# A change to a kernel

A Trainium2 kernel in raw Bass. Each change is traced through the code before it is run; then its result is given, and at the end why.

## The inputs

The reference program's inputs, by name, type and shape:

~~~text
x: float32 [4, 384, 48, 48]
L0_conv_conv_w: float32 [384, 1, 7, 7]
L0_conv_bn_gamma: float32 [384]
L0_conv_bn_beta: float32 [384]
L0_conv_bn_mean: float32 [384]
L0_conv_bn_var: float32 [384]
L0_conv_ln_gamma: float32 [384]
L0_conv_ln_beta: float32 [384]
L0_conv_qkv_w: float32 [1152, 384]
L0_conv_qkv_b: float32 [1152]
L0_conv_proj_w: float32 [384, 384]
L0_conv_proj_b: float32 [384]
L1_conv_dw_w: float32 [384, 1, 7, 7]
L1_conv_dw_b: float32 [384]
L1_conv_ln_g: float32 [384]
L1_conv_ln_b: float32 [384]
L1_conv_w1: float32 [384, 1536]
L1_conv_b1: float32 [1536]
L1_conv_grn_g: float32 [1536]
L1_conv_grn_b: float32 [1536]
L1_conv_w2: float32 [1536, 384]
L1_conv_b2: float32 [384]
~~~

## The kernel

This version passes the check below. Parts that the changes do not touch are left out, as marked.

~~~python
from contextlib import ExitStack
from itertools import product
import numpy as np
import concourse.bass as bass
from concourse import mybir
from concourse.alu_op_type import AluOpType as ALU
F32 = mybir.dt.float32
F32R = mybir.dt.float32r
ACT = mybir.ActivationFunctionType
AX = mybir.AxisListType
B, C, H, W = 4, 384, 48, 48
N = H * W
P = 128
CT = C // P
HEADS, HD = 8, 48
CHUNK = 384
NCH = N // CHUNK
FH = 4 * C
FT = FH // P
PR, PW = 8, 4
PS = PR * PW
PC = P // PS
PG = C // PC
RB, WB = H // PR, W // PW
RUN = RB * WB
TALL = (RB + 1) * WB
TAPS = 6 * PS
KS = 7
LATE = KS // 2
HALF_S = PS // 2
# ... lines 31 to 34 left out
def f32(ap):
    return ap.bitcast(F32)
# ... lines 37 to 51 left out
def half_pieces(n):
    return ((HALF_S, PS, WB),) if n % 2 else ((0, EARLY_S, 0), (EARLY_S, HALF_S, WB))
def at_least(eng, sem, count):
    if not isinstance(count, int) or count > 0:
        eng.wait_ge(sem, count)
class SplitWeights:
    PIECE = 1152
    def __init__(self, nc, held, staged, tag, *sources):
# ... lines 60 to 63 left out
        self.raw = [staged.enter_context(nc.sbuf_tensor(f"{tag}_raw{n}", [P, w], F32)) for n, w in enumerate(widths)]
# ... lines 65 to 68 left out
    def load(self, sp):
        for raw, src in zip(self.raw, self.sources):
            sp.dma_start(raw[:], src).then_inc(self.arrived, 16)
    def round(self, act, i):
        n, cut = self.cuts[i]
        if i == 0:
            act.wait_ge(self.arrived, 16 * len(self.sources))
        act.activation(self.hi[n][:, cut], self.raw[n][:, cut], ACT.Copy).then_inc(self.rounded, 1)
    def low(self, dve, i):
        n, cut = self.cuts[i]
        dve.wait_ge(self.rounded, i + 1)
        dve.tensor_tensor(self.lo[n][:, cut], self.raw[n][:, cut], f32(self.hi[n][:, cut]), ALU.subtract).then_inc(self.ready, 1)
def conv_stage(nc, tag, src, taps, affine, dst, beside, nb=B):
    BESIDE_AT = {8 * (i + 1): i for i in range(len(beside.cuts))}
    assert max(BESIDE_AT) < PG
    with ExitStack() as ctx:
        def sb(name, shape, dt=F32):
            return ctx.enter_context(nc.sbuf_tensor(f"{tag}_{name}", shape, dt))
        def psum(name, shape):
# ... lines 88 to 94 stand in the diff
        x_hi = sb("x_hi", [P, 3, WB + 2, RB + 2, nb], F32R)
        x_lo = sb("x_lo", [P, 3, WB + 2, RB + 2, nb], F32R)
        par = sb("par", [P, affine.shape[1], PG])
        scale, shift = sb("scale", [P, PG]), sb("shift", [P, PG])
        tmp = sb("tmp", [P, 3, PG])
        eps_bn = sb("eps_bn", [P, 1])
        res = sb("res", [P, 3, nb, RB + 1, WB])
        acc = psum("acc", [P, 3, 512])
        x_in = [sem(f"x_in{k}") for k in range(3)]
        tap_in = [sem(f"tap_in{k}") for k in range(3)]
        stored = [sem(f"stored{k}") for k in range(3)]
        par_in, zeroed, bn_sd, bn_dve = sem("par_in"), sem("zeroed"), sem("bn_sd"), sem("bn_dve")
        raw_zeroed = sem("raw_zeroed")
        x_hi_made, x_lo_made = sem("x_hi_made"), sem("x_lo_made")
        band_hi_made, band_lo_made = sem("band_hi_made"), sem("band_lo_made")
        conv_done, res_made = sem("conv_done"), sem("res_made")
        src_v = (src.rearrange("(g c) s b n -> g (c s) b n", c=PC) if len(src.shape) == 4 else
                 src.rearrange("b (g c) (s n) -> g (c s) b n", c=PC, s=PS))
        dst_v = dst.rearrange("(g c) s b n -> g (c s) (b n)", c=PC)
# ... lines 114 to 118 left out
        def inner(t, k):
            return t[:, k, 1:WB + 1, 1:RB + 1, :]
        def within(g):
            return g < PG
        def uses(g, k):
            return (g - k) // 3
        block = ctx.enter_context(nc.Block())
        @block.sync
        def _(sp):
            def load(g):
                k, use = g % 3, g // 3
                at_least(sp, x_lo_made, g - 2)
                sp.dma_start(x_raw[:, k].rearrange("p b r w -> p b (r w)"), src_v[g]).then_inc(x_in[k], 16)
                at_least(sp, band_lo_made, g - 2)
                if g < 3:
# ... lines 134 to 140 stand in the diff
            load(2)
            beside.load(sp)
            for g in range(3, PG):
                load(g)
            for k in range(3):
                sp.wait_ge(stored[k], PG // 3 * 16)
        @block.scalar
        def _(act):
# ... lines 149 to 155 stand in the diff
                act.activation(res[:, k].rearrange("p b r w -> p w r b"), acc[:, k, 0:nb * (RB + 1) * WB].rearrange(
                    "p (w r b) -> p w r b", r=RB + 1, b=nb), ACT.Identity,
                               scale=scale[:, bass.ds(g, 1)], bias=shift[:, bass.ds(g, 1)]).then_inc(res_made, 1)
            def store(g, k):
                act.wait_ge(res_made, g + 1)
                act.dma_start(dst_v[g], res[:, k].rearrange("p b r w -> p (b r w)")).then_inc(stored[k], 16)
            def body(g, k):
                if within(g + 1):
                    band(g + 1, (k + 1) % 3)
                if not isinstance(g, int) or g >= 2:
                    store(g - 2, (k + 1) % 3)
                act.wait_ge(x_in[k], uses(g, k) * 16 + 16)
                at_least(act, conv_done, g - 2)
                act.activation(inner(x_hi, k), x_raw[:, k].rearrange("p b r w -> p w r b"), ACT.Copy).then_inc(x_hi_made, 1)
                if g >= 1:
                    finish(g - 1, (k + 2) % 3)
                if g in BESIDE_AT:
                    beside.round(act, BESIDE_AT[g])
            band(0, 0)
            act.wait_ge(par_in, 16)
            act.wait_ge(zeroed, 2)
            if batch_norm:
                act.activation(tmp[:, 0], par[:, 3], ACT.Sqrt, bias=eps_bn[:, 0:1]).then_inc(bn_sd, 1)
            act.wait_ge(bn_dve, steps_bn)
            groups(act, body)
            finish(PG - 1, (PG - 1) % 3)
            for g in (PG - 2, PG - 1):
                store(g, g % 3)
        @block.vector
        def _(dve):
# ... lines 186 to 192 stand in the diff
                dve.tensor_tensor(inner(x_lo, k), x_raw[:, k].rearrange("p b r w -> p w r b"), f32(inner(x_hi, k)),
                                  ALU.subtract).then_inc(x_lo_made, 1)
                if within(g + 1):
                    band(g + 1, (k + 1) % 3)
                if g - 1 in BESIDE_AT:
                    beside.low(dve, BESIDE_AT[g - 1])
            dve.memset(eps_bn[:], 1e-5)
            dve.memset(f32(x_hi[:]), 0.0).then_inc(zeroed, 1)
            dve.memset(f32(x_lo[:]), 0.0).then_inc(zeroed, 1)
            dve.wait_ge(par_in, 16)
            if batch_norm:
                dve.wait_ge(bn_sd, 1)
                dve.reciprocal(tmp[:, 1], tmp[:, 0]).then_inc(bn_dve, 1)
                dve.wait_ge(bn_dve, 1)
                dve.tensor_tensor(scale[:], par[:, 0], tmp[:, 1], ALU.mult).then_inc(bn_dve, 1)
# ... lines 208 to 210 left out
                dve.tensor_tensor(shift[:], par[:, 1], tmp[:, 2], ALU.subtract).then_inc(bn_dve, 1)
# ... lines 212 to 218 left out
        def _(pool):
            for k in range(3):
                pool.memset(band_raw[:, k], 0.0).then_inc(raw_zeroed, 1)
                pool.wait_ge(raw_zeroed, k + 1)
        @block.tensor
        def _(pe):
            def body(g, k):
                pe.wait_ge(band_hi_made, g + 1)
                pe.wait_ge(x_lo_made, g + 1)
                at_least(pe, res_made, g - 2)
                for j, (mat, x) in enumerate(((band_hi, x_hi), (band_hi, x_lo), (band_lo, x_hi))):
                    if j == 2:
                        pe.wait_ge(band_lo_made, g + 1)
                    for o in range(2):
                        for e in range(3):
                            last = pe.matmul(acc[:, k, 0:nb * (RB + 1) * WB],
# ... lines 235 to 239 left out
def qkv_stage(nc, ident, x, local, ln_g, ln_b, w, qb, kb, q_outs, k_outs, v_out, nb=B):
    S = nb * NCH
    NT = CHUNK // P
    OUTS = NT + 2 * CT
    with ExitStack() as ctx:
        def sb(name, shape, dt=F32):
            return ctx.enter_context(nc.sbuf_tensor(f"n_{name}", shape, dt))
        def psum(name, shape):
            return ctx.enter_context(nc.psum_tensor(f"n_{name}", shape, F32))
        def sem(name):
            return ctx.enter_context(nc.semaphore(f"n_{name}"))
# ... lines 251 to 261 left out
        full = sb("full", [P, 2, CT, CHUNK])
# ... lines 263 to 280 left out
        normed, full_made, hi_made, lo_made = sem("normed"), sem("full_made"), sem("hi_made"), sem("lo_made")
# ... lines 282 to 300 left out
        def _(sp):
# ... lines 302 to 316 left out
            for it in range(S + 3):
# ... lines 318 to 321 left out
                if it % 3 == 1 and it // 3 + 1 < 2 * nb:
# ... lines 323 to 340 left out
        def _(dve):
# ... lines 342 to 357 left out
            def normal(which, j, t):
                dve.tensor_scalar(nrm[:, which, j % 2, t], ps_tok[:, t, 0:C], mv[:, t, 0:1], rstd[:, t:t + 1],
                                  ALU.subtract, ALU.mult).then_inc(normed, 1)
            def v_low(s, j, t):
# ... lines 362 to 364 left out
                dve.tensor_tensor(f32r(v[:, j % 2, t, :, 1, :]), slot(j, t).rearrange("p (h d) -> p h d", d=HD),
                                  v[:, j % 2, t, :, 0, :], ALU.subtract).then_inc(out_taken, 1)
            def k_low(s, j, t):
# ... lines 368 to 370 left out
                dve.scalar_tensor_tensor(out=k_lo[:, j % 2, t], in0=slot(j, NT + t), scalar=qk_bias[:, 1, t:t + 1],
                                         in1=f32(k_hi[:, j % 2, t]), op0=ALU.add, op1=ALU.subtract).then_inc(out_taken, 1)
# ... lines 373 to 411 left out
        def _(act):
# ... lines 413 to 421 left out
            def v_high(s, j, t):
# ... lines 423 to 425 left out
                act.activation(f32r(v[:, j % 2, t, :, 0, :]), slot(j, t).rearrange("p (h d) -> p h d", d=HD),
                               ACT.Copy).then_inc(v_hi_made, 1)
# ... lines 428 to 432 left out
            def high(n, m, t):
                act.wait_ge(full_made, n * CT + t + 1)
                act.activation(hi[:, m, t], full[:, m, t], ACT.Copy).then_inc(hi_made, 1)
            def body(it, j):
# ... lines 437 to 446 left out
                if turns:
                    at_least(act, lo_made, (n - 1) * CT)
                    at_least(act, out_done, (n - 1) * OUTS)
                    for t in range(CT):
                        affine(full[:, m, t], n * 2, t).then_inc(full_made, 1)
# ... lines 452 to 468 left out
                if ends:
                    at_least(act, q_stored, (s - 1) * 32)
                    for t in range(CT):
                        act.wait_ge(out_taken, s * OUTS + NT + CT + t + 1)
                        act.activation(q_hi[:, k, t], q_full[:, k, t], ACT.Copy).then_inc(q_hi_made, 1)
            chunks(act, body)
        @block.gpsimd
        def _(pool):
            def body(it, j):
                s, n = it - 2, it - 1
                k, m = j % 2, (j + 1) % 2
                if earlier(it, 1):
                    at_least(pool, out_done, (n - 1) * OUTS)
                    for t in range(CT):
                        pool.wait_ge(hi_made, n * CT + t + 1)
                        pool.tensor_tensor(lo[:, m, t], full[:, m, t], f32(hi[:, m, t]), ALU.subtract).then_inc(lo_made, 1)
                if earlier(it, 2):
                    at_least(pool, q_stored, (s - 1) * 32)
                    for t in range(CT):
                        pool.wait_ge(q_hi_made, s * CT + t + 1)
                        pool.tensor_tensor(q_lo[:, k, t], q_full[:, k, t], f32(q_hi[:, k, t]), ALU.subtract).then_inc(q_lo_made, 1)
            chunks(pool, body)
        @block.tensor
        def _(pe):
# ... lines 493 to 523 left out
            def body(it, j):
# ... lines 525 to 543 left out
                if earlier(it, 1):
                    pe.wait_ge(full_made, n * CT + CT)
# ... lines 546 to 549 left out
def attend_stage(nc, ident, q_in, k_in, v_in, out, nb=B):
    NHEAD = nb * HEADS
    KT = N // P
    PAIRS = KT // 2
    STEPS = NCH * PAIRS
    LAG = 4
# ... lines 556 to 559 left out
    assert UNITS == STEPS and (2 * STEPS) % SLOTS == 0
# ... lines 561 to 569 left out
    AHEAD = STEPS - MAX_FROM
    assert (NHEAD - 2) % TURN == 0 and TURN % 2 == 0
    HALF = STEPS // 2
    COMB_AT = {PAIRS * c + PAIRS - 1 + LAG + 2: c for c in range(NCH)}
    LO_DVE = [n for n in range(STEPS) if n % 2 == 1]
    ON_DVE = {n: i for i, n in enumerate(LO_DVE)}
    ON_POOL = {n: i for i, n in enumerate(n for n in range(STEPS) if n not in ON_DVE)}
    with ExitStack() as ctx:
        def sb(name, shape, dt=F32):
            return ctx.enter_context(nc.sbuf_tensor(f"a_{name}", shape, dt))
        def psum(name, shape):
            return ctx.enter_context(nc.psum_tensor(f"a_{name}", shape, F32))
        def sem(name):
            return ctx.enter_context(nc.semaphore(f"a_{name}"))
# ... lines 584 to 621 left out
        def slot(par, n):
            return (par * STEPS + n) % SLOTS
        def back(h, n, d):
            return (h, n - d) if n >= d else (h - 1, n - d + STEPS)
        def bodies(body, eng):
            body(-1, 1, main=False, prev=False, nxt=True)
            body(0, 0, main=True, prev=False, nxt=True)
            with eng.Fori(0, (NHEAD - 2) // TURN) as i:
                for j in range(1, TURN + 1):
                    body(i * TURN + j, j % 2, main=True, prev=True, nxt=True)
            body(NHEAD - 1, 1, main=True, prev=True, nxt=False)
            body(NHEAD, 0, main=False, prev=True, nxt=False)
# ... lines 634 to 637 left out
        def max_unit(h, par, n, main, nxt):
            if n >= MAX_FROM and nxt:
                return h + 1, 1 - par, n - MAX_FROM
            if n < MAX_FROM and main:
                return h, par, n + STEPS - MAX_FROM
# ... lines 643 to 645 left out
        def _(sp):
            def load(g):
                b, h = g // HEADS, g % HEADS
                sp.wait_ge(q_k_hi_in, g * 64)
                at_least(sp, s_done, (g - 1) * STEPS)
# ... lines 651 to 661 left out
                at_least(sp, o_done, (g - 1) * STEPS)
# ... lines 663 to 691 left out
        def _(pool):
# ... lines 693 to 703 left out
            def body(h, par, main, prev, nxt):
                for n in range(STEPS):
                    if main and n in ON_POOL:
                        pool.wait_ge(e_hi_made, h * STEPS + n + 1)
                        at_least(pool, o_done, h * STEPS + n - SLOTS + 1)
                        e = slot(par, n)
                        pool.tensor_tensor(e_lo[:, e], e_full[:, e], f32(e_hi[:, e]), ALU.subtract).then_inc(lo_pool, 1)
            bodies(body, pool)
        @block.scalar
        def _(act):
            def hi_of(h, par, n):
                act.wait_ge(e_made, h * STEPS + n + 1)
                at_least(act, o_done, h * STEPS + n - SLOTS + 1)
                act.activation(e_hi[:, slot(par, n)], e_full[:, slot(par, n)], ACT.Copy).then_inc(e_hi_made, 1)
            def take_out(h, c):
                act.wait_ge(o_done, h * STEPS + PAIRS * (c + 1))
                at_least(act, comb_done, h * NCH + c - 1)
                act.activation(o_t[:, c % 2], ps_o[0:ROW + 1, 0:CHUNK], ACT.Copy).then_inc(o_out, 1)
            def row_of_maxima(h, par, half):
                act.wait_ge(row_turned, h * 2 + half + 1)
                at_least(act, row_in[half], h * 16)
                act.activation(f32r(mx_row[:, half]), ps_x[0:HQ, 0:P], ACT.Copy, scale=-1.0).then_inc(row_out, 1)
# ... lines 726 to 730 left out
            def body(h, par, main, prev, nxt):
                for n in range(STEPS):
                    c, r = divmod(n - LAG - 1, PAIRS)
                    if main and n >= LAG + PAIRS and r == PAIRS - 1:
                        take_out(h, c)
                    if prev and n == LAG:
                        take_out(h - 1, NCH - 1)
                    if main:
                        act.wait_ge(s_done, h * STEPS + n + 1)
                        p_h, p_n = back(h, n, SLOTS)
                        if prev or n >= SLOTS:
# ... lines 742 to 746 left out
                    if n == 0 and prev:
                        hi_of(h - 1, 1 - par, STEPS - 1)
                    if nxt and n == FOLD_0_AT + TURN_LAG:
                        row_of_maxima(h + 1, 1 - par, 0)
                    if main and n == FOLD_1_AT + TURN_LAG:
# ... lines 752 to 754 left out
        def _(dve):
# ... lines 756 to 760 left out
            def lo_of(h, par, n):
                dve.wait_ge(e_hi_made, h * STEPS + n + 1)
                at_least(dve, o_done, h * STEPS + n - SLOTS + 1)
                e = slot(par, n)
                dve.tensor_tensor(e_lo[:, e], e_full[:, e], f32(e_hi[:, e]), ALU.subtract).then_inc(lo_dve, 1)
# ... lines 766 to 787 left out
            def body(h, par, main, prev, nxt):
                for n in range(STEPS):
                    unit = max_unit(h, par, n, main, nxt)
                    if unit is not None:
                        maxima(*unit)
                    if prev and n < 2 and n - 2 + STEPS in ON_DVE:
                        lo_of(h - 1, 1 - par, n - 2 + STEPS)
                    if main and n >= 2 and n - 2 in ON_DVE:
                        lo_of(h, par, n - 2)
                    if main and n in COMB_AT:
                        normalise(h, COMB_AT[n])
                    if prev and n + STEPS in COMB_AT:
                        normalise(h - 1, COMB_AT[n + STEPS])
                    if nxt and n == FOLD_0_AT:
                        fold(h + 1, 1 - par, 0)
                    if main and n == FOLD_1_AT:
# ... lines 804 to 806 left out
        def _(pe):
# ... lines 808 to 827 left out
            def scores(h, par, n):
# ... lines 829 to 834 left out
                at_least(pe, e_made, h * STEPS + n - 1)
# ... lines 836 to 844 left out
            def products(h, par, n):
                c, r = divmod(n, PAIRS)
                if n == 0:
                    pe.wait_ge(v_in_sem, (h + 1) * 16)
                if r == 0:
                    at_least(pe, o_out, h * NCH + c)
                pe.wait_ge(e_hi_made, h * STEPS + n + 1)
                wait_lo(pe, h, n)
                for j, part in enumerate((e_hi, e_lo)):
                    for t in range(2):
                        last = pe.matmul(ps_o[0:ROW + 1, 0:CHUNK], v[:, par, 2 * r + t, 0:ROW + 1], part[:, slot(par, n), t],
                                         start=r == 0 and j == 0 and t == 0, stop=r == PAIRS - 1 and j == 1 and t == 1)
                last.then_inc(o_done, 1)
            def combine(h, c):
                take_ps_x(o_made, h * NCH + c + 1)
                pe.wait_ge(o_out, h * NCH + c + 1)
                for t in range(3):
                    last = pe.matmul(ps_x[:, t * (HD + 1):(t + 1) * (HD + 1)], o_t[:, c % 2, t * P:(t + 1) * P],
                                     comb[:], start=True, stop=True)
                last.then_inc(comb_done, 1)
            def turn(h, par, half):
                take_ps_x(row_out, h * 2 + half + 1)
                pe.wait_ge(mx_fin, h * 2 + half + 1)
                pe.transpose(ps_x[0:HQ, 0:P], mx[:, par, half * HQ:(half + 1) * HQ], ident[:]).then_inc(row_turned, 1)
            def body(h, par, main, prev, nxt):
# ... lines 870 to 875 stand in the diff
                    if unit is not None:
                        maxima(*unit)
                    if main and n in COMB_AT:
                        combine(h, COMB_AT[n])
                    if prev and n + STEPS in COMB_AT:
                        combine(h - 1, COMB_AT[n + STEPS])
                    if nxt and n == FOLD_0_AT + TURN_LAG:
# ... lines 883 to 892 stand in the diff
    T3 = CHUNK // P
    with ExitStack() as ctx:
        def sb(name, shape, dt=F32):
            return ctx.enter_context(nc.sbuf_tensor(f"p_{name}", shape, dt))
        def psum(name, shape):
            return ctx.enter_context(nc.psum_tensor(f"p_{name}", shape, F32))
        def sem(name):
            return ctx.enter_context(nc.semaphore(f"p_{name}"))
        w_hi, w_lo = (part[2][:].rearrange("p (t n) -> p t n", t=CT) for part in (w.hi, w.lo))
        vb = sb("vb", [P, CT])
        pb = sb("pb", [P, CT])
        o_tok = sb("o_tok", [P, 2, T3, C])
        res = sb("res", [P, 3, CT, CHUNK])
        o_hi = sb("o_hi", [P, 2, CT, CHUNK], F32R)
# ... lines 907 to 911 left out
        hi_made, lo_made, y_done, y_made, stored = (sem("hi_made"), sem("lo_made"), sem("y_done"), sem("y_made"),
# ... lines 913 to 918 left out
        def _(sp):
            sp.dma_start(vb[:], v_bias.rearrange("(t p) -> p t", p=P), allow_slow_non_contiguous=True).then_inc(par_in, 16)
            sp.dma_start(pb[:], p_bias.rearrange("(t p) -> p t", p=P), allow_slow_non_contiguous=True).then_inc(par_in, 16)
            for it in range(S + 2):
                if it < S:
# ... lines 924 to 927 left out
                    at_least(sp, y_made, (it - 2) * CT)
                    sp.dma_start(res[:, it % 3], x_v[it // NCH, :, :, (it % NCH) * CHUNK:(it % NCH + 1) * CHUNK]).then_inc(res_in, 16)
                if it >= 2:
                    s = it - 2
                    at_least(sp, stored, s * 16)
                    sp.wait_ge(y_made, s * CT + CT)
# ... lines 934 to 945 left out
        def _(dve):
            dve.wait_ge(par_in, 32)
            for it in range(S + 1):
                if it < S:
                    for t in range(CT):
                        dve.wait_ge(hi_made, it * CT + t + 1)
                        dve.scalar_tensor_tensor(out=o_lo[:, it % 2, t], in0=ps_t[:, t, 0:CHUNK], scalar=vb[:, t:t + 1],
                                                 in1=f32(o_hi[:, it % 2, t]), op0=ALU.add,
                                                 op1=ALU.subtract).then_inc(lo_made, 1)
                if it >= 1:
# ... lines 956 to 958 left out
                    for t in range(CT):
                        dve.wait_ge(y_done, s * CT + t + 1)
                        dve.scalar_tensor_tensor(out=yt[:, s % 2, t], in0=ps_y[:, t, 0:CHUNK], scalar=pb[:, t:t + 1],
                                                 in1=res[:, s % 3, t], op0=ALU.add, op1=ALU.add).then_inc(y_made, 1)
        @block.tensor
        def _(pe):
# ... lines 965 to 972 left out
            def mul(s, k):
                pe.wait_ge(lo_made, (s + 1) * CT)
                for m in range(CT):
                    at_least(pe, y_made, (s - 1) * CT + m + 1)
# ... lines 977 to 986 left out
def mlp_stage(nc, ident, ones, src, ln_g, ln_b, w, b1, grn_g, grn_b, b2, y, out, nb=B):
    with ExitStack() as ctx:
        def sb(name, shape, dt=F32):
            return ctx.enter_context(nc.sbuf_tensor(f"m_{name}", shape, dt))
        def psum(name, shape):
            return ctx.enter_context(nc.psum_tensor(f"m_{name}", shape, F32))
        def sem(name):
            return ctx.enter_context(nc.semaphore(f"m_{name}"))
        NF = NCH * FT
        NC3 = NCH * CT
        w1_hi, w1_lo = (part[0][:].rearrange("p (t n) -> p t n", t=CT) for part in (w.hi, w.lo))
        w2_hi, w2_lo = (part[1][:].rearrange("p (t n) -> p t n", t=FT) for part in (w.hi, w.lo))
        hid = sb("hid", [P, FT, N])
        io = sb("io", [P, CT, CHUNK])
        full = sb("full", [P, CT, CHUNK])
        x_hi, x_lo = sb("x_hi", [P, CT, CHUNK], F32R), sb("x_lo", [P, CT, CHUNK], F32R)
        h_hi, h_lo = sb("h_hi", [P, 2, CHUNK], F32R), sb("h_lo", [P, 2, CHUNK], F32R)
        junk = sb("junk", [P, CHUNK])
        par = sb("par", [P, 3, FT])
        bias2, gam, bet = sb("bias2", [P, CT]), sb("gam", [P, CT]), sb("bet", [P, CT])
        sq = sb("sq", [P, FT, NCH])
        tot, gx, nx, gn, scale = (sb(n, [P, FT]) for n in ("tot", "gx", "nx", "gn", "scale"))
        mean = sb("mean", [P, 3])
        NT = CHUNK // P
        st, mv, sd, rstd, eps = sb("st", [P, NT, 6]), sb("mv", [P, NT, 2]), sb("sd", [P, NT]), sb("rstd", [P, NT]), sb("eps", [P, 1])
        ps_h, ps_y, ps_ln = psum("ps_h", [P, 3, 512]), psum("ps_y", [P, CT, 512]), psum("ps_ln", [P, 2, 512])
        ps_sum = ps_ln[:, 1, 0:FT]
# ... lines 1014 to 1020 stand in the diff
        h_used, y_done, y_made, stored = sem("h_used"), sem("y_done"), sem("y_made"), sem("stored")
        USES = FT - 1
        TOK_AT, SD_AT, NORMAL_AT = 2, 2, 3
        CH_AT = {7: 0, 8: 1, 9: 2}
        X_AT = {2: 0, 3: 1, 4: 2}
        NEXT_LN, NEXT_X = 3, 4
        NEXT_STATS, NEXT_SD, NEXT_NORMAL = {2: 0, 3: 1, 4: 2}, 5, {6: 0, 7: 1, 8: 2}
        NEXT_CH = {9: 0, 10: 1, 11: 2}
        def slot_used(eng, b, n):
            c, f = divmod(n - 2, FT)
            if n < 2:
                at_least(eng, y_done, b * NC3)
            elif f == FT - 1:
                eng.wait_ge(y_done, (b * NCH + c + 1) * CT)
# ... lines 1035 to 1037 left out
        def pieces(c):
            found, at = [], c * CHUNK
            while at < (c + 1) * CHUNK:
                s, r = divmod(at, RUN)
                shift = 0 if s < EARLY_S else WB
                if r or (s + 1) * RUN > (c + 1) * CHUNK:
                    upto = min((s + 1) * RUN, (c + 1) * CHUNK)
                    found.append((at - c * CHUNK, s, s + 1, shift + r, shift + r + upto - at))
                else:
                    last = min((c + 1) * CHUNK // RUN, EARLY_S if s < EARLY_S else PS)
                    upto = last * RUN
                    found.append((at - c * CHUNK, s, last, shift, shift + RUN))
                at = upto
            return found
        PIECES = [len(pieces(c)) * CT * 16 for c in range(NCH)]
        def landed(u):
# ... lines 1054 to 1062 stand in the diff
            at = max(u % NCH, 1) * CHUNK
            return hid[:, CT:2 * CT, at:at + CHUNK]
        block = ctx.enter_context(nc.Block())
        @block.sync
        def _(sp):
            def raw(u):
# ... lines 1069 to 1075 stand in the diff
                        sp.dma_start(raw_of(u)[:, t, at:at + (s1 - s0) * (n1 - n0)].rearrange("p (s n) -> p s n", n=n1 - n0),
                                     src[t * P:(t + 1) * P, s0:s1, b, n0:n1]).then_inc(raw_in, 16)
            def results(b):
                for c in range(NCH):
                    if c == 0:
                        sp.wait_ge(to_tok, (b + 1) * NC3)
                    at_least(sp, stored, (b * NCH + c) * 16)
                    sp.dma_start(io[:], y_v[b, c]).then_inc(res_in, 16)
                    sp.wait_ge(y_made, b * NC3 + (c + 1) * CT)
                    sp.dma_start(out_v[b, c], io[:]).then_inc(stored, 16)
# ... lines 1086 to 1091 stand in the diff
            for i, v in enumerate((b1, grn_g, grn_b)):
# ... lines 1093 to 1100 stand in the diff
            sp.wait_ge(stored, nb * NCH * 16)
        @block.scalar
        def _(act):
            def affine(u, t):
                act.wait_ge(to_ch, u * 3 + t + 1)
                if t == 0:
                    at_least(act, x_lo_made, u * CT)
                act.activation(full[:, t], ps_ln[:, (t + 1) % 2, 0:CHUNK], ACT.Identity, scale=gam[:, t:t + 1],
                               bias=bet[:, t:t + 1]).then_inc(full_made, 1)
            def deviation(u):
                act.wait_ge(stats, (u + 1) * 2 * NT)
                act.activation(sd[:], mv[:, :, 1], ACT.Sqrt, bias=eps[:, 0:1]).then_inc(sd_made, 1)
# ... lines 1113 to 1127 stand in the diff
                        if c + 1 < NCH and f == SD_AT:
                            deviation(u + 1)
                        if c + 1 < NCH and f in CH_AT:
                            affine(u + 1, CH_AT[f])
            def down(b):
                act.wait_ge(tot_made, b + 1)
                act.activation(gx[:], tot[:], ACT.Sqrt).then_inc(gx_made, 1)
                for n in range(NF):
                    c, f = divmod(n, FT)
                    act.wait_ge(scaled, b * NF + n + 1)
                    slot_used(act, b, n)
                    act.activation(h_hi[:, n % 2], hid[:, f, c * CHUNK:(c + 1) * CHUNK], ACT.Copy).then_inc(h_hi_made, 1)
                    if b + 1 < nb and c == NEXT_LN and f == NEXT_SD:
# ... lines 1141 to 1154 stand in the diff
                down(b)
        @block.vector
        def _(dve):
            def statistics(u, t):
                dve.wait_ge(to_tok, u * 3 + t + 1)
                dve.bn_stats(st[:, t], tok_of(u)[:, t, 0:C]).then_inc(stats, 1)
            def moments(u):
                dve.wait_ge(stats, u * 2 * NT + NT)
                for t in range(NT):
                    dve.bn_aggr(mv[:, t], st[:, t]).then_inc(stats, 1)
            def inverse(u):
                dve.wait_ge(sd_made, u + 1)
                dve.reciprocal(rstd[:], sd[:]).then_inc(rs_made, 1)
                at_least(dve, to_ch, u * 3)
                dve.wait_ge(rs_made, u + 1)
# ... lines 1170 to 1178 stand in the diff
                dve.tensor_reduce(tot[:], sq[:], AX.X, ALU.add).then_inc(tot_made, 1)
                dve.wait_ge(gsum_done, b + 1)
                dve.tensor_reduce(mean[:, 0:1], ps_sum, AX.X, ALU.add).then_inc(grn_step, 1)
                at = b * GRN
                dve.wait_ge(grn_step, at + 1)
                dve.tensor_scalar(mean[:, 1:2], mean[:, 0:1], 1.0 / FH, 1e-6, ALU.mult, ALU.add).then_inc(grn_step, 1)
                dve.wait_ge(grn_step, at + 2)
                dve.reciprocal(mean[:, 2:3], mean[:, 1:2]).then_inc(grn_step, 1)
                dve.wait_ge(grn_step, at + 3)
                dve.tensor_scalar(nx[:], gx[:], mean[:, 2:3], None, ALU.mult).then_inc(grn_step, 1)
                dve.wait_ge(grn_step, at + 4)
                dve.tensor_tensor(gn[:], nx[:], par[:, 1], ALU.mult).then_inc(grn_step, 1)
                dve.wait_ge(grn_step, at + 5)
                dve.tensor_scalar(scale[:], gn[:], 1.0, None, ALU.add).then_inc(grn_step, 1)
# ... lines 1193 to 1201 stand in the diff
                            for t in range(NT):
                                statistics(u + 1, t)
                            moments(u + 1)
                        if c + 1 < NCH and f == NORMAL_AT:
# ... lines 1206 to 1214 stand in the diff
                dve.wait_ge(res_in, (b * NCH + c + 1) * 16)
                for t in range(CT):
                    dve.wait_ge(y_done, (b * NCH + c) * CT + t + 1)
                    dve.scalar_tensor_tensor(out=io[:, t], in0=ps_y[:, t, 0:CHUNK], scalar=bias2[:, t:t + 1],
                                             in1=io[:, t], op0=ALU.add, op1=ALU.add).then_inc(y_made, 1)
            def affine(b, n):
                c, f = divmod(n, FT)
                part = hid[:, f, c * CHUNK:(c + 1) * CHUNK]
                dve.tensor_scalar(part, part, scale[:, f:f + 1], par[:, 2, f:f + 1], ALU.mult, ALU.add).then_inc(scaled, 1)
            def down(b):
                grn(b)
                dve.wait_ge(grn_step, (b + 1) * GRN)
                affine(b, 0)
                for c in range(NCH):
                    ahead = (b + 1) * NCH if b + 1 < nb else None
                    for f in range(FT):
                        n = c * FT + f
                        if n + 1 < NF:
                            affine(b, n + 1)
                        dve.wait_ge(h_hi_made, b * NF + n + 1)
                        slot_used(dve, b, n)
                        dve.tensor_tensor(h_lo[:, n % 2], hid[:, f, c * CHUNK:(c + 1) * CHUNK], f32(h_hi[:, n % 2]),
                                          ALU.subtract).then_inc(h_lo_made, 1)
                        if f == 0 and c > 0:
                            sums(b, c - 1)
                        if ahead is not None and c == NEXT_LN:
                            if f in NEXT_STATS:
                                statistics(ahead, NEXT_STATS[f])
                                if NEXT_STATS[f] == NT - 1:
                                    moments(ahead)
                            if f in NEXT_NORMAL:
                                if NEXT_NORMAL[f] == 0:
# ... lines 1247 to 1252 stand in the diff
            for t in range(NT):
                statistics(0, t)
            moments(0)
            inverse(0)
# ... lines 1257 to 1262 stand in the diff
                up(b)
                down(b)
        @block.tensor
        def _(pe):
            def tokens(u):
                pe.wait_ge(raw_in, landed(u))
                for t in range(NT):
                    for c in range(CT):
                        last = pe.transpose(tok_of(u)[:, t, c * P:(c + 1) * P], raw_of(u)[:, c, t * P:(t + 1) * P], ident[:])
                    last.then_inc(to_tok, 1)
            def channels(u, c):
                pe.wait_ge(normed, u * 3 + 3)
                at_least(pe, full_made, u * 3 + c - 1)
                for t in range(3):
                    last = pe.transpose(ps_ln[:, (c + 1) % 2, t * P:(t + 1) * P], nrm_of(u)[:, t, c * P:(c + 1) * P], ident[:])
                last.then_inc(to_ch, 1)
            def up(b, c):
                u = b * NCH + c
                for f in range(FT):
                    n = c * FT + f
                    if c + 1 < NCH and f == TOK_AT:
                        tokens(u + 1)
                    if c + 1 < NCH and f in CH_AT:
                        channels(u + 1, CH_AT[f])
# ... lines 1287 to 1294 stand in the diff
                            last.then_inc(x_free, 1)
                    last.then_inc(h_done, 1)
            def down(b, c):
                for f in range(FT):
                    n = c * FT + f
                    if b + 1 < nb and c == NEXT_LN and f == TOK_AT:
                        tokens((b + 1) * NCH)
                    if b + 1 < nb and c == NEXT_LN and f in NEXT_CH:
                        channels((b + 1) * NCH, NEXT_CH[f])
                    pe.wait_ge(h_hi_made, b * NF + n + 1)
                    pe.wait_ge(h_lo_made, b * NF + n + 1)
                    for m in range(CT):
                        if f == 0:
                            at_least(pe, y_made, (b * NCH + c - 1) * CT + m + 1)
                        for j, (wp, hp) in enumerate(((w2_hi, h_hi), (w2_hi, h_lo), (w2_lo, h_hi))):
                            last = pe.matmul(ps_y[:, m, 0:CHUNK], wp[:, f, m * P:(m + 1) * P], hp[:, n % 2],
                                             start=f == 0 and j == 0, stop=f == FT - 1 and j == 2)
                        if f == FT - 1:
                            last.then_inc(y_done, 1)
                    if f < FT - 1:
# ... lines 1315 to 1319 left out
            for b in range(nb):
# ... lines 1321 to 1324 left out
                pe.wait_ge(full_made, (b + 1) * NC3)
# ... lines 1326 to 1328 left out
def build(nc, a, out):
# ... lines 1330 to 1333 left out
    local, local1 = scratch("local", (C, PS, B, TALL)), scratch("local1", (C, PS, B, TALL))
# ... lines 1335 to 1349 left out
def kernel(**inputs):
# ... lines 1351 to 1355 left out
    def by_group(table):
        return np.broadcast_to(table.reshape(-1, PG, PC).transpose(2, 0, 1)[:, None], (PC, PS, table.shape[0], PG)).reshape(P, -1, PG)
    def padded(taps):
        out = np.zeros((PG, PC, PR, PW, 2, 3, PR, PW), np.float32)
        taps = taps.reshape(PG, PC, KS, KS)
        for hi, wi, o, e, row, col in product(range(PR), range(PW), range(2), range(3), range(PR), range(PW)):
            down = PR * (1 - o) + hi - (row + PR - LATE) % PR
            right = PW * (1 - e) + wi - col + LATE
            if 0 <= down < KS and 0 <= right < KS:
                out[:, :, hi, wi, o, e, row, col] = taps[:, :, down, right]
# ... lines 1366 to 1369 left out
    arrays = {
        "x": x.transpose(0, 1, 3, 5, 2, 4).reshape(B, C, N),
        "x_conv": x.transpose(1, 3, 5, 0, 2, 4).reshape(C, PS, B, RUN),
# ... lines 1373 to 1392 left out
~~~

## The check

Each version is built for the chip and then run in the instruction-level simulator with its race detector on. The run must end, and the outputs must be finite and agree with the reference within bounds. A version can fail by a data race, a semaphore race, a deadlock, NaN or inf, wrong values, a read of memory that it has not written, or a refusal by the build. The simulator fills memory that was never written with NaN and refuses most reads of bytes that still belong to an earlier tile. The race detector takes semaphore waits and drains, with what follows from them, as order. Queue order serves between TensorE's matmuls and transposes, except in the row-tile case below; on another engine it does not order a compute instruction's write after an earlier compute instruction's read, whatever the distance. It also counts as data races, when nothing orders them, two engines on one PSUM bank and 32-partition quadrant, reads included; two matmuls from different row tiles of one tiling mode into one bank and quadrant; and two Pool instructions in which different Q7 cores both read or both write the same 16 partitions, the cores being counted from each operand's start partition. A wait on an engine's compute instruction covers its earlier compute instructions. Most reads of SBUF or PSUM bytes last written under another tensor's name are refused, padding included.

## Change 1, to the kernel above

~~~diff
--- before.py
+++ after.py
@@ -88,7 +88,7 @@
             return ctx.enter_context(nc.psum_tensor(f"{tag}_{name}", shape, F32))
         def sem(name):
             return ctx.enter_context(nc.semaphore(f"{tag}_{name}"))
-        band_raw = sb("band_raw", [P, 3, 6, PC, PS])
+        band_raw = sb("band_raw", [P, 3, PC, 6, PS])
         band_hi = sb("band_hi", [P, 3, 6, PC, PS], F32R)
         band_lo = sb("band_lo", [P, 3, 6, PC, PS], F32R)
         x_raw = sb("x_raw", [P, 3, nb, RB, WB])
@@ -134,7 +134,7 @@
                     sp.wait_ge(raw_zeroed, g + 1)
                 for c in range(PC):
                     rows = slice(c * PS, (c + 1) * PS)
-                    sp.dma_start(band_raw[rows, k, :, c, :], taps[g, rows].rearrange("p (o s) -> p o s", s=PS)).then_inc(tap_in[k], 16)
+                    sp.dma_start(band_raw[rows, k, c].rearrange("p o s -> p (o s)"), taps[g, rows]).then_inc(tap_in[k], 16)
             load(0)
             sp.dma_start(par[:], affine).then_inc(par_in, 16)
             load(1)
@@ -149,7 +149,7 @@
             def band(g, k):
                 act.wait_ge(tap_in[k], (uses(g, k) + 1) * PC * 16)
                 at_least(act, conv_done, g - 2)
-                act.activation(band_hi[:, k], band_raw[:, k], ACT.Copy).then_inc(band_hi_made, 1)
+                act.activation(band_hi[:, k], band_raw[:, k].rearrange("p c o s -> p o c s"), ACT.Copy).then_inc(band_hi_made, 1)
             def finish(g, k):
                 act.wait_ge(conv_done, g + 1)
                 at_least(act, stored[k], uses(g, k) * 16)
@@ -186,7 +186,7 @@
             def band(g, k):
                 dve.wait_ge(band_hi_made, g + 1)
                 at_least(dve, conv_done, g - 2)
-                dve.tensor_tensor(band_lo[:, k], band_raw[:, k], f32(band_hi[:, k]), ALU.subtract).then_inc(band_lo_made, 1)
+                dve.tensor_tensor(band_lo[:, k], band_raw[:, k].rearrange("p c o s -> p o c s"), f32(band_hi[:, k]), ALU.subtract).then_inc(band_lo_made, 1)
             def body(g, k):
                 at_least(dve, conv_done, g - 2)
                 dve.wait_ge(x_hi_made, g + 1)
@@ -870,6 +870,10 @@
                 if prev:
                     free[0] = (o_made, (h - 1) * NCH + NCH - 1)
                 for n in range(STEPS):
+                    if prev and n < LAG:
+                        products(h - 1, 1 - par, n - LAG + STEPS)
+                    if main and n >= LAG:
+                        products(h, par, n - LAG)
                     if main:
                         scores(h, par, n)
                     unit = max_unit(h, par, n, main, nxt)
@@ -883,10 +887,6 @@
                         turn(h + 1, 1 - par, 0)
                     if main and n == FOLD_1_AT + TURN_LAG:
                         turn(h, par, 1)
-                    if prev and n < LAG:
-                        products(h - 1, 1 - par, n - LAG + STEPS)
-                    if main and n >= LAG:
-                        products(h, par, n - LAG)
             bodies(body, pe)
 def project_stage(nc, ident, o, w, v_bias, p_bias, x, y, nb=B):
     S = nb * NCH
@@ -1014,7 +1014,7 @@
         par_in, raw_in, res_in = sem("par_in"), sem("raw_in"), sem("res_in")
         to_tok, stats, sd_made, rs_made, normed, to_ch, full_made, eps_made = (sem(n) for n in (
             "to_tok", "stats", "sd_made", "rs_made", "normed", "to_ch", "full_made", "eps_made"))
-        x_free, x_hi_made, x_lo_made = sem("x_free"), sem("x_hi_made"), sem("x_lo_made")
+        x_free, x_hi_made, x_mid_made, x_lo_made = sem("x_free"), sem("x_hi_made"), sem("x_mid_made"), sem("x_lo_made")
         h_done, h_made, sq_made = sem("h_done"), sem("h_made"), sem("sq_made")
         tot_made, gx_made, gsum_done, grn_step = sem("tot_made"), sem("gx_made"), sem("gsum_done"), sem("grn_step")
         scaled, h_hi_made, h_lo_made = sem("scaled"), sem("h_hi_made"), sem("h_lo_made")
@@ -1054,9 +1054,9 @@
             return u // NCH * sum(PIECES) + sum(PIECES[:u % NCH + 1])
         y_v = y.rearrange("b (t p) (s n) -> b s p t n", p=P, n=CHUNK)
         out_v = out.rearrange("b (t p) (s n) -> b s p t n", p=P, n=CHUNK)
-        first_raw = hid[:, 0:CT, CHUNK:2 * CHUNK]
+        early_raw = [hid[:, 0:CT, (c + 1) * CHUNK:(c + 2) * CHUNK] for c in range(2)]
         def raw_of(u):
-            return io if u % NCH else first_raw
+            return io if u % NCH > 1 else early_raw[u % NCH]
         def tok_of(u):
             return ps_h if u and u % NCH == 0 else ps_y
         def nrm_of(u):
@@ -1069,7 +1069,7 @@
                 b, c = divmod(u, NCH)
                 if c:
                     sp.wait_ge(to_tok, u * 3)
-                if c == 1:
+                if c == 2:
                     at_least(sp, stored, b * NCH * 16)
                 for at, s0, s1, n0, n1 in pieces(c):
                     for t in range(CT):
@@ -1086,6 +1086,8 @@
                     if c == 1 and b + 1 < nb:
                         sp.wait_ge(h_lo_made, b * NF + 2 * FT)
                         raw((b + 1) * NCH)
+                    if c == NEXT_X and b + 1 < nb:
+                        raw((b + 1) * NCH + 1)
             raw(0)
             for part, v in ((gam, ln_g), (bet, ln_b), (bias2, b2)):
                 sp.dma_start(part[:], v.rearrange("(t p) -> p t", p=P), allow_slow_non_contiguous=True).then_inc(par_in, 16)
@@ -1093,8 +1095,6 @@
                 sp.dma_start(par[:, i], v.rearrange("(t p) -> p t", p=P), allow_slow_non_contiguous=True).then_inc(par_in, 16)
             raw(1)
             for b in range(nb):
-                if b:
-                    raw(b * NCH + 1)
                 for c in range(2, NCH):
                     raw(b * NCH + c)
                 results(b)
@@ -1113,15 +1113,17 @@
             def x_high(u, t):
                 act.wait_ge(full_made, u * 3 + t + 1)
                 act.activation(x_hi[:, t], full[:, t], ACT.Copy).then_inc(x_hi_made, 1)
+            def x_highs(u):
+                at_least(act, x_free, u)
+                for t in (0, 2):
+                    x_high(u, t)
             def up(b):
                 for c in range(NCH):
                     u = b * NCH + c
-                    if c:
-                        act.wait_ge(x_free, u)
-                        for t in range(CT):
-                            x_high(u, t)
                     for f in range(FT):
                         n = c * FT + f
+                        if c + 1 < NCH and f == FT - 1:
+                            x_highs(u + 1)
                         act.wait_ge(h_done, b * NF + n + 1)
                         act.activation(hid[:, f, c * CHUNK:(c + 1) * CHUNK], ps_h[:, f % 3, 0:CHUNK], ACT.Gelu,
                                        bias=par[:, 0, f:f + 1]).then_inc(h_made, 1)
@@ -1141,14 +1143,14 @@
                         deviation((b + 1) * NCH)
                     if b + 1 < nb and c == NEXT_LN and f in NEXT_CH:
                         affine((b + 1) * NCH, NEXT_CH[f])
-                    if b + 1 < nb and c == NEXT_X and f in X_AT:
+                    if b + 1 < nb and c == NEXT_X and f in X_AT and X_AT[f] != 1:
                         x_high((b + 1) * NCH, X_AT[f])
             act.wait_ge(eps_made, 1)
             deviation(0)
             act.wait_ge(par_in, 96)
             for t in range(CT):
                 affine(0, t)
-            for t in range(CT):
+            for t in (0, 2):
                 x_high(0, t)
             for b in range(nb):
                 up(b)
@@ -1170,9 +1172,17 @@
             def normal(u, t):
                 dve.tensor_scalar(nrm_of(u)[:, t], tok_of(u)[:, t, 0:C], mv[:, t, 0:1], rstd[:, t:t + 1],
                                   ALU.subtract, ALU.mult).then_inc(normed, 1)
+            def x_mid(u):
+                at_least(dve, x_free, u)
+                dve.wait_ge(full_made, u * 3 + 2)
+                dve.tensor_copy(x_hi[:, 1], full[:, 1]).then_inc(x_mid_made, 1)
             def x_low(u, t):
-                dve.wait_ge(x_hi_made, u * CT + t + 1)
-                at_least(dve, h_done, u * FT)
+                if t == 0:
+                    at_least(dve, h_done, u * FT)
+                if t == 1:
+                    dve.wait_ge(x_mid_made, u + 1)
+                else:
+                    dve.wait_ge(x_hi_made, u * 2 + t // 2 + 1)
                 dve.tensor_tensor(x_lo[:, t], full[:, t], f32(x_hi[:, t]), ALU.subtract).then_inc(x_lo_made, 1)
             def grn(b):
                 dve.wait_ge(sq_made, (b + 1) * NF)
@@ -1193,9 +1203,6 @@
             def up(b):
                 for c in range(NCH):
                     u = b * NCH + c
-                    if c:
-                        for t in range(CT):
-                            x_low(u, t)
                     for f in range(FT):
                         n = c * FT + f
                         if c + 1 < NCH and f == TOK_AT:
@@ -1206,9 +1213,14 @@
                             inverse(u + 1)
                             for t in range(NT):
                                 normal(u + 1, t)
+                        if c + 1 < NCH and f == FT - 1:
+                            x_mid(u + 1)
                         dve.wait_ge(h_made, b * NF + n + 1)
                         at_least(dve, sq_made, b * NF + n)
                         part = hid[:, f, c * CHUNK:(c + 1) * CHUNK]
+                        if c + 1 < NCH and f == FT - 1:
+                            for t in range(CT):
+                                x_low(u + 1, t)
                         dve.tensor_tensor_reduce(junk[:], part, part, 1.0, 0.0, ALU.mult, ALU.add,
                                                  sq[:, f, c:c + 1]).then_inc(sq_made, 1)
             def sums(b, c):
@@ -1247,6 +1259,8 @@
                                     inverse(ahead)
                                 normal(ahead, NEXT_NORMAL[f])
                         if ahead is not None and c == NEXT_X and f in X_AT:
+                            if X_AT[f] == 0:
+                                x_mid(ahead)
                             x_low(ahead, X_AT[f])
                 sums(b, NCH - 1)
             dve.memset(eps[:], 1e-6).then_inc(eps_made, 1)
@@ -1257,6 +1271,7 @@
             for t in range(NT):
                 normal(0, t)
             dve.wait_ge(par_in, 96)
+            x_mid(0)
             for t in range(CT):
                 x_low(0, t)
             for b in range(nb):
@@ -1287,8 +1302,13 @@
                     at_least(pe, h_made, b * NF + n - 2)
                     for j, (wp, xp) in enumerate(((w1_hi, x_hi), (w1_lo, x_hi), (w1_hi, x_lo))):
                         for t in range(CT):
-                            if f == 0 and j != 1:
-                                pe.wait_ge(x_lo_made if j else x_hi_made, u * CT + t + 1)
+                            if f == 0 and j == 2:
+                                pe.wait_ge(x_lo_made, u * CT + t + 1)
+                            if f == 0 and j == 0:
+                                if t == 1:
+                                    pe.wait_ge(x_mid_made, u + 1)
+                                else:
+                                    pe.wait_ge(x_hi_made, u * 2 + t // 2 + 1)
                             last = pe.matmul(ps_h[:, f % 3, 0:CHUNK], wp[:, t, f * P:(f + 1) * P], xp[:, t],
                                              start=j == 0 and t == 0, stop=j == 2 and t == CT - 1)
                         if f == FT - 1 and j == 1:
~~~

### Trace

1. The diff in order.
 - conv: `band_raw` goes from `[P, 3, 6, PC, PS]` to `[P, 3, PC, 6, PS]`; the tap DMA writes `band_raw[rows, k, c]`; the ACT and DVE `band` reads use a "p c o s -> p o c s" view.
 - attend, PE body: `products` moves from the end of step n to before `scores`.
 - mlp: new semaphore `x_mid_made`.
 - mlp: `early_raw` gives units with u % 6 of 0 and 1 a place in `hid`; `io` serves units 2 to 5. The `stored` wait moves from c == 1 to c == 2, and raw((b+1)*6+1) is issued inside `results(b)` at c == 4.
 - mlp ACT: `x_highs` makes parts 0 and 2 at f == FT-1. DVE: `x_mid` makes part 1, and `x_low` moves to the end of the previous unit. The PE waits follow.

2. Band layout. PC = 128/32 = 4 and TAPS = 192. Each DMA writes 32 rows × 192 contiguous elements from `taps[g, rows]`, also [32, 192]. Block c of rows c*32 onward receives taps and the rest stays zero, as under the old index `[rows, k, :, c, :]`. The view is [P, 6, 4, 32], three free dimensions, like the "p w r b" operand of x_lo in the same stage. Slot bytes and semaphores are unchanged, and `tap_in` still counts 64 per use. Nothing is wrong here.

3. Attend: can the earlier `products` deadlock? PAIRS = 9, STEPS = 54, LAG = 4.
 - PE step 13: products(9) waits for `o_out` of chunk 0. ACT's `take_out(h, 0)` comes at the start of its step 13, before its s_done wait, and needs o_done through product 8, issued in PE step 12. ACT step 12 needs scores(12), also issued earlier.
 - PE step 4: products(h, 0) waits for take_out(h-1, 5), at the start of ACT step 4. That needs product 53, issued in PE step 3.
 - Low parts: product n-4 needs DVE or Pool work of about step n-2, whose PE maxima, combine and turn inputs were issued by then.
 - `products` touches ps_o only, and `take_ps_x` is not called in it. No cycle shows.

4. mlp `x_highs`, `x_mid`, `x_low`. FT = 12, NCH = 6. At c = 0, f = 11, ACT runs x_highs(1): `x_free` ≥ 1, incremented by PE after j == 1 of f = 11, the last reader of x_hi in unit 0. PE needs h_made n-2 = 9 there, already given. full_made 4 and 6 come from ACT's affine at f = 7 to 9. x_hi_made becomes 3, 4.
 DVE x_mid(1) waits x_free 1 and full_made 5, then writes x_hi[:, 1]. x_low(1, 0) waits h_done 12, so PE has finished x_lo; it then waits x_hi_made 3. Parts 1 and 2 wait x_mid_made 2 and x_hi_made 4. PE uses the same formulas.
 Is `full` overwritten early? affine(u, 0) waits x_lo_made u*3, which covers x_low, the earlier x_mid on DVE, and both x_high reads through x_hi_made. That closes it. At b + 1, x_mid(6) waits x_free 6, reached at c = 5 of up(0); x_high(6, 0) and x_high(6, 2) follow ACT's h_done waits of up(0). The DVE copy into an F32R tile resembles the F32R outputs of x_lo.

5. `early_raw[1]` in `hid`: columns 768 to 1151 of f = 0..2, i.e. chunk 2. For b = 0, raw(1) lands there, tokens(1) reads it in up c = 0 f = 2, and gelu overwrites it at c = 2 after later h_done waits. `nrm_of` uses f = 3..5, so it is disjoint.
 For b = 1, raw(7) is issued after SP's wait y_made ≥ 15. That implies y_done of chunk 4, hence PE's h_hi_made and h_lo_made waits through chunk 4, so every read of chunk 2 is over. The write into `hid` is ordered.

6. raw_in sharing. raw(7) waits to_tok ≥ 21, so tokens(6) has run and raw(6) landed. raw(8) waits to_tok ≥ 24 and stored ≥ 96 before touching io. Issue order 0, 1, ..., 6, 7, 8 matches `landed`. tokens(6) sits in PE down c = 3, before SP's c == 4 point, so no hang follows.

7. Which waits went with the removed `if b: raw(b * NCH + 1)`? It used to wait stored ≥ b*96, as io needed all stores of the previous image. Those stores follow y_made ≥ b*18, i.e. sums(b-1, 5). So tokens(7), waiting raw_in for unit 7, was ordered after sums(0, 5). Does tokens(7) need that order?
 tok_of(7): `return ps_h if u and u % NCH == 0 else ps_y`, and 7 % 6 = 1, so tokens(7) transposes into ps_y, banks t = 0..2. sums(0, 5) reads `ps_y[:, t, 0:CHUNK]` of the same banks, all 128 partitions.

8. Search for another order from sums(0, 5) to tokens(7).
 - raw_in: raw(7) now follows y_made 15, given by sums(0, 4) at DVE c = 5 f = 0. sums(0, 5) gives y_made 16 to 18, at the very end of DVE's down.
 - PE down c = 5 waits y_made only to (5-1)*3+3 = 15.
 - PE up(1, 0), f = 0 and 1: x_hi_made, x_mid_made and x_lo_made for unit 6 come from c = 4 of down(0), before sums(0, 5). h_made waits are 72-2 = 70 and 71, satisfied since up(0). tokens(7) comes at f = 2 ahead of that step's h_made wait, itself only 72.
 - y_done runs PE to DVE, the wrong direction.
 The PE loop lines 1321 to 1324 are left out; no wait on y_made is visible there or in `tokens`.
 Thus PE can finish chunk 5, run f = 0 and 1 of up(1, 0), and transpose into ps_y with no order against DVE's reads. The Trainium skill's PSUM page says TensorE writes and VectorE reads on one bank and quadrant must be kept apart by semaphores, and a collision corrupts data. The same unordered pair is also a write after a read.

9. Is the following unit safe? raw(8) does wait stored ≥ 96, so tokens(8) is ordered. The gap is only the second unit of images 1 to 3. For image 0 no earlier sums exist.

10. Weighing: the layout, the product move, the x_mid handshake and the hid reuse close on printed waits. The load's old place, behind SP's waits for y_made ≥ b*18 and stored ≥ b*96, was what ordered ps_y reuse, and no printed line replaces it. A detector that counts order by waits should report PE's tokens(7) write against DVE's sums(0, 5) read, independent of timing. Wrong values could follow only behind that. The forecast is a data race on ps_y.

Verdict before the run: it fails with a data race (chance of passing: 9 in 100).

### Result

The version failed with a data race.

~~~text
PsumBankConflict: PSUM bank conflict (core 0): PE WRITE(m_ps_y) and the earlier DVE READ(m_ps_y) both use PSUM bank 3, partitions 0-31, and nothing orders them: the earlier instruction is DVE instruction #4754 and engine PE is only synchronized with DVE instructions through #4753.
Prior Instruction I-44998 : DVE TensorScalarPtr wait:S[m_y_done]>=16 out=[dt.float32@m_io_set:[[1152, 128], [1, 384]]] in=[dt.float32@m_ps_y_set:[[1536, 128], [1, 384]], dt.float32@m_bias2_set:[[3, 128], [1, 1]], dt.float32@m_io_set:[[1152, 128], [1, 384]]] op0=AluOpType.add reverse0=False op1=AluOpType.add reverse1=False apply_transpose=False is_tensor_scalar_addr=False is_scalar_tensor_tensor=True is_tensor_tensor_scan=False negate_second_output=False  update:S[m_y_made]++1
Current Instruction I-48911 :  PE Matmult wait:S[m_raw_in]>=960 out=[dt.float32@m_ps_y_set:[[1536, 128], [1, 128]]] in=[dt.float32@ident_set:[[128, 128], [1, 128]], dt.float32@m_hid_set+768:[[27648, 128], [1, 128]]] start_tensor_calc=True stop_tensor_calc=True is_transpose=True tile_size=(128, 128) tile_position=(0, 0) 
~~~

## Trying a fix

Steps 7 and 8 found it: the DVE instruction waiting for m_y_done >= 16 is sums(0, 5) at t = 0; the PE transpose waiting for m_raw_in >= 960 is in tokens(7). tokens must itself wait for the previous image's last y_made, covering units 13 and 19 too.

~~~diff
--- before.py
+++ after.py
@@ -1282,4 +1282,6 @@
             def tokens(u):
                 pe.wait_ge(raw_in, landed(u))
+                if u % NCH == 1:
+                    at_least(pe, y_made, u // NCH * NC3)
                 for t in range(NT):
                     for c in range(CT):
~~~

The counts for units 7, 13 and 19 are 18, 36 and 54, exactly the y_made total after each previous image, so all three ps_y banks have been read. Unit 1 has count zero and skips the wait. DVE reaches those sums with inputs that PE and SP supply before tokens(7), so no cycle appears. raw(7) stays early. The remaining risk is a later fault in images 1 to 3 that this race hid. Chance of passing: 89 in 100.

The patched version passed the check.

The pass confirms that a wait for 18, 36 and 54 `y_made` orders the transposes and that no other fault was hidden behind the race; the patched version was not run on a chip. It cures the fault. The early load into `hid` stays; only the overlap of these transposes with the last `sums` goes. One wait covers all three banks, where a wait per `t` in `tokens` would also do.

## Why change 1 failed

The deciding rule is in the check and in the Trainium skill's PSUM page: two engines on one bank and quadrant need semaphore order. Before the change SP issued that load after the whole of `results(b - 1)`, so behind its last `y_made` wait (for b * 18) as well as behind `at_least(sp, stored, b * NCH * 16)` at c == 1, and this gave it, through the load that `tokens` waits for. On a chip an overlap raises an error and corrupts data, and an early transpose would overwrite unread sums; not run.

The trace in hindsight. Steps 7 and 8 decided it and hold: the order that left when the load moved, then the search for another order.

Step 8 leaned on left-out lines in PE's image loop ("no wait on y_made is visible there"); the message settles that none ordered the pair. The patched version passed the whole check, so the hang in attend, asked about in step 3, does not occur, and the `x_mid` handshake of step 4 and the reuse of `hid` in step 5 stand as traced.

To carry over. When a load is moved to another buffer and issued ahead of waits that it used to follow because the old buffer no longer needs them, check what else those waits ordered through the load's consumer, such as reuse of the PSUM banks the consumer writes.
